# A change to a kernel

A Trainium2 kernel in Tile for eight cores. Each change is traced through the code before it is run; then its result is given, and at the end why.

## The inputs

From the reference program:

~~~python
kernel_name = 'mk_prb_d2_jaxref_r8_2454fa'
~~~

The reference program's inputs, by name, type and shape, before any split over the cores:

~~~text
L0_attn_x: bfloat16 [2, 1024, 128]
L0_attn_Wq: bfloat16 [128, 1024]
L0_attn_bq: bfloat16 [1024]
L0_attn_Wkv: bfloat16 [128, 256]
L0_attn_bkv: bfloat16 [256]
L0_attn_Wo: bfloat16 [1024, 128]
L0_ffn_router_w: bfloat16 [128, 14]
L0_ffn_w1: bfloat16 [14, 128, 256]
L0_ffn_b1: bfloat16 [14, 256]
L0_ffn_w2: bfloat16 [14, 256, 128]
L0_ffn_b2: bfloat16 [14, 128]
L1_attn_W_in: bfloat16 [128, 512]
L1_attn_W_delta: bfloat16 [256, 256]
L1_attn_b_delta: bfloat16 [256]
L1_attn_W_B: bfloat16 [256, 16]
L1_attn_W_C: bfloat16 [256, 16]
L1_attn_A_log: bfloat16 [256, 16]
L1_attn_D_param: bfloat16 [256]
L1_attn_W_out: bfloat16 [256, 128]
L1_ffn_gate_w: bfloat16 [8, 128]
L1_ffn_w1: bfloat16 [8, 512, 128]
L1_ffn_w2: bfloat16 [8, 128, 512]
~~~

## The kernel

This version passes the check below.

~~~python
import math
from contextlib import ExitStack
import numpy as np
import ml_dtypes
import concourse.bass as bass
from concourse import mybir
F32 = mybir.dt.float32
BF = mybir.dt.bfloat16
ALU = mybir.AluOpType
ACTF = mybir.ActivationFunctionType
AX = mybir.AxisListType
GROUPS = [list(range(8))]
ALL = ("core_a", "core_b", "hbm")
ORDERED = {mybir.EngineType.Activation, mybir.EngineType.DVE, mybir.EngineType.SP, mybir.EngineType.PE}
LNEXP = "natural_log_exp_and_others"
def input_shard_spec():
    return {
        "L0_attn_x": ("core_a", None, None),
        "L1_attn_W_delta": (None, ("core_b", "hbm")),
        "L1_attn_b_delta": (("core_b", "hbm"),),
        "L1_attn_A_log": (("core_b", "hbm"), None),
        "L1_attn_D_param": (("core_b", "hbm"),),
        "L1_ffn_w1": (ALL, None, None),
        "L1_ffn_w2": (ALL, None, None),
    }
def _tables():
    bf = ml_dtypes.bfloat16
    pos = np.arange(1024, dtype=np.float32)[:, None]
    inv = np.exp(-math.log(10000.0) * np.arange(0, 128, 2, dtype=np.float32) / 128)
    ang = pos * inv[None, :]
    pe = np.zeros((1024, 128), np.float32)
    pe[:, 0::2] = np.sin(ang)
    pe[:, 1::2] = np.cos(ang)
    peT = np.ascontiguousarray(pe.T)
    own = np.zeros((4, 128, 288), np.float32)
    for j in range(4):
        own[j, :, 0:256] = peT[:, j::4]
        own[j, :, 256:288] = np.arange(128)[:, None] <= 4 * np.arange(32)[None, :] + j
    mis = np.zeros((128, 248), np.float32)
    mis[:, 0:128] = np.eye(128)
    for d in range(8):
        mis[16 * d:16 * d + 16, 128 + 56 + d] = 1
    return dict(peT=peT.astype(bf), own=own.astype(bf), mis=mis.astype(bf))
def kernel(tc, ins, outs):
    nc = tc.nc
    T = {k: nc.inline_tensor(v, name="tab_" + k) for k, v in _tables().items()}
    V, S, G, PE = nc.vector, nc.scalar, nc.gpsimd, nc.tensor
    sy = nc.sync
    out = outs[0]
    cbd = [nc.dram_tensor(f"cbd{h}", [8 * 128], BF) for h in range(2)]
    ohd = nc.dram_tensor("ohd", [14 * 256], BF)
    with tc.tile_pool(name="w", bufs=1) as wp, tc.tile_pool(name="s", bufs=1) as sp, \
            tc.tile_pool(name="r", bufs=2) as rp, \
            tc.tile_pool(name="ps", bufs=5, space=bass.MemoryType.PSUM) as psp, \
            tc.tile_pool(name="pa", bufs=1, space=bass.MemoryType.PSUM) as pap:
        def ps(shape=(128, 512), dt=F32):
            return psp.tile(list(shape), dt, name="ps", tag="ps")
        main = ExitStack()
        main.enter_context(tc.block(name="main", schedule_with_timeline_sim=True))
        main.enter_context(tc.manual_schedule(engines=ORDERED))
        b_pe = PE.partition_id() // 4
        def table(name):
            tc.keep_in_program_order(S.preload_act_table_set(name))
        table(LNEXP)
        def load(name, shape, src, eng=None):
            t = wp.tile(list(shape), BF, name=name)
            (eng or sy).dma_start(out=t[:], in_=src)
            return t
        x = ins["L0_attn_x"]
        xk = wp.tile([128, 2, 4, 128], BF, name="xk")
        xkv = x[0, :, :].rearrange("(h p g) d -> h p g d", h=2, g=4)
        for h in range(2):
            sy.dma_start(out=xk[:, h, :, :], in_=xkv[h, :, :, :])
        mis = load("mis", (128, 248), T["mis"][:, :], S)
        rw = load("rw", (128, 14), ins["L0_ffn_router_w"][:, :], S)
        wkv = load("wkv", (128, 256), ins["L0_attn_Wkv"][:, :])
        wq = load("wq", (128, 1024), ins["L0_attn_Wq"][:, :])
        j_sy = sy.partition_id() % 4
        own = wp.tile([128, 288], BF, name="own")
        sy.dma_start(out=own[:], in_=T["own"][bass.ds(j_sy, 1), :, :])
        peT = load("peT", (128, 1024), T["peT"][:, :])
        w10 = load("w10", (128, 14, 256), ins["L0_ffn_w1"][:, :, :].rearrange("e d f -> d e f"))
        we1 = load("we1", (128, 4, 128), ins["L1_ffn_w1"][0, :, :].rearrange("(p c) d -> p c d", c=4))
        we2 = load("we2", (128, 512), ins["L1_ffn_w2"][0, :, :])
        bk = load("bk", (128, 1), ins["L0_attn_bkv"][0:128].rearrange("(d o) -> d o", o=1), G)
        bq = load("bq", (128, 8), ins["L0_attn_bq"][:].rearrange("(h d) -> d h", d=128), G)
        b1 = load("b1", (14, 256), ins["L0_ffn_b1"][:, :], G)
        b2 = load("b2", (14, 128), ins["L0_ffn_b2"][:, :], G)
        bv = load("bv", (128, 1), ins["L0_attn_bkv"][128:256].rearrange("(d o) -> d o", o=1), G)
        dpar = wp.tile([128, 1], BF, name="dpar")
        G.memset(dpar[:], 0.0)
        wout = wp.tile([128, 4, 128], BF, name="wout")
        wno = wp.tile([128, 2, 64], BF, name="wno")
        ident = mis[:, 0:128]
        mask = own[:, 256:288]
        eps = wp.tile([128, 1], F32, name="eps")
        V.memset(eps[:], 1e-5)
        nh = wp.tile([128, 1], F32, name="nh")
        V.memset(nh[:], -0.5)
        junk = wp.tile([128, 512], BF, name="junk")
        V.memset(junk[:], 0.0)
        warm = pap.tile([128, 512], F32, name="warm", tag="yp")
        for _ in range(8):
            PE.matmul(warm[:], lhsT=junk[:, 0:128], rhs=junk[:], start=True, stop=True)
        j_v = V.partition_id() % 4
        b_v = V.partition_id() // 4
        vv = sp.tile([128, 8, 132], BF, name="vv")
        V.memset(vv[:, :, 128:129], 1.0)
        identf = wp.tile([128, 128], F32, name="identf")
        G.tensor_copy(out=identf[:], in_=ident)
        rwf = sp.tile([128, 14], F32, name="rwf")
        G.tensor_copy(out=rwf[:], in_=rw[:])
        ohT = sp.tile([128, 256], BF, name="ohT")
        G.memset(ohT[:], 0.0)
        xo = sp.tile([128, 2, 128], BF, name="xo")
        bkf = sp.tile([128, 1], F32, name="bkf")
        G.tensor_copy(out=bkf[:], in_=bk[:])
        bvf = sp.tile([128, 1], F32, name="bvf")
        G.tensor_copy(out=bvf[:], in_=bv[:])
        bqf = sp.tile([128, 8], F32, name="bqf")
        G.tensor_copy(out=bqf[:], in_=bq[:])
        mvk = sp.tile([128, 2, 4, 2], F32, name="mvk")
        rsk = sp.tile([128, 2, 4], F32, name="rsk")
        kept = {}
        def once(name, shape, dt=F32):
            if name not in kept:
                kept[name] = sp.tile(shape, dt, name=name)
            return kept[name]
        def ln_stats(xs, mv, nm, gap=None):
            n = len(xs)
            st = once("st" + nm, [128, n, 6])
            for k in range(n):
                V.bn_stats(out=st[:, k, :], in_=xs[k])
            if gap:
                gap()
            for k in range(n):
                V.bn_aggr(out=mv[k], in_=st[:, k, :])
        def rstd_act(h):
            S.activation(out=rsk[:, h, :], in_=mvk[:, h, :, 1], func=ACTF.Ln, bias=eps[:, 0:1])
            S.activation(out=rsk[:, h, :], in_=rsk[:, h, :], func=ACTF.Exp, scale=-0.5)
        def ln_apply(o, xin, mean, rs, eng=V):
            eng.tensor_scalar(out=o, in0=xin, scalar1=mean, scalar2=rs, op0=ALU.subtract, op1=ALU.mult)
        xnk = sp.tile([128, 2, 4, 128], BF, name="xnk")
        xnT = sp.tile([128, 1024], BF, name="xnT")
        kT = sp.tile([128, 1024], BF, name="kT")
        xno = sp.tile([128, 2, 128], F32, name="xno")
        xnoTf = sp.tile([128, 2, 128], F32, name="xnoTf")
        xnoT = sp.tile([128, 256], BF, name="xnoT")
        def ln_norm(h, eng):
            for g in range(4):
                ln_apply(xnk[:, h, g, :], xk[:, h, g, :], mvk[:, h, g, 0:1], rsk[:, h, g:g + 1], eng)
        def ln_T(h):
            tp = ps((128, 4, 128), BF)
            for g in range(4):
                PE.transpose(tp[:, g, :], xnk[:, h, g, :], ident)
                if h == 0:
                    PE.matmul(warm[:, 0:128 if g < 3 else 512], lhsT=ident,
                              rhs=xnk[:, 0, 0 if g == 3 else g:g + 1, :].rearrange("p g d -> p (g d)"), start=True,
                              stop=True)
            o = xnT[:, h * 512:(h + 1) * 512].rearrange("d (p g) -> d g p", g=4)
            if h == 0:
                S.copy(out=o, in_=tp[:])
            else:
                V.tensor_copy(out=o, in_=tp[:])
        kps = {}
        def k_mm(h, eng):
            p = kps[h] = ps()
            sl = slice(h * 512, (h + 1) * 512)
            PE.matmul(p[:], lhsT=wkv[:, 0:128], rhs=xnT[:, sl], start=True, stop=eng is not S)
            if eng is S:
                PE.matmul(p[:], lhsT=ident, rhs=peT[:, sl], start=False, stop=True)
                S.activation(out=kT[:, sl], in_=p[:], func=ACTF.Identity, bias=bkf[:, 0:1])
        def k_out(h):
            sl = slice(h * 512, (h + 1) * 512)
            V.scalar_tensor_tensor(out=kT[:, sl], in0=kps[h][:], scalar=bkf[:, 0:1], in1=peT[:, sl], op0=ALU.add,
                                   op1=ALU.add)
        def v_mm(h):
            p = ps((128, 4, 128))
            for k in range(4):
                kb = 4 * h + k
                PE.matmul(p[:, k, :], lhsT=xnT[:, kb * 128:(kb + 1) * 128], rhs=wkv[:, 128:256], start=True, stop=True)
            S.copy(out=vv[:, 4 * h:4 * h + 4, 0:128], in_=p[:])
        qT = sp.tile([128, 8, 8, 32], BF, name="qT")
        def q_mm(hh, eng):
            p = ps((128, 2, 256))
            for k in range(2):
                h = hh * 2 + k
                PE.matmul(p[:, k, :], lhsT=wq[:, h * 128:(h + 1) * 128], rhs=xnoT[:], start=True, stop=eng is V)
                if eng is not V:
                    PE.matmul(p[:, k, :], lhsT=ident, rhs=own[:, 0:256], start=False, stop=True)
            for k in range(2):
                h = hh * 2 + k
                o = qT[:, h, :, :].rearrange("p g r -> p (g r)")
                if eng is V:
                    V.scalar_tensor_tensor(out=o, in0=p[:, k, :], scalar=bqf[:, h:h + 1], in1=own[:, 0:256],
                                           op0=ALU.add, op1=ALU.add)
                else:
                    S.activation(out=o, in_=p[:, k, :], func=ACTF.Identity, bias=bqf[:, h:h + 1])
        scale = 1.0 / math.sqrt(128)
        oT = sp.tile([128, 2, 8, 4, 32], BF, name="oT")
        zall = sp.tile([128, 4, 4], F32, name="zall")
        class Chunk:
            def __init__(self, c):
                self.c = c
                self.order = ([0, 1] if c > 1 else []) + [2 * c, 2 * c + 1] + list(range(2 if c > 1 else 0, 2 * c))
                self.left = {0: 0, 2: 0}
                for kb in self.order:
                    for blk in self.blocks(kb):
                        self.left[blk // 2 * 2] += 1
                self.seen = set()
                self.pend = []
                self.todo = list(self.order)
                self.oa = None
            def blocks(self, kb):
                return range(2 if kb == 2 * self.c + 1 else 0, 4)
            def score(self, n=1):
                c = self.c
                for _ in range(n):
                    kb = self.todo.pop(0)
                    off = 256 if kb == 2 * c + 1 else 0
                    p = ps()
                    PE.matmul(p[:, off:], lhsT=kT[:, kb * 128:(kb + 1) * 128],
                              rhs=qT[:, :, 2 * c + off // 256:2 * c + 2, :].rearrange("p h g r -> p g h r"),
                              start=True, stop=True)
                    pt = rp.tile([128, 512], BF, name="pt", tag="pt", bufs=8)
                    S.activation(out=pt[:, off:], in_=p[:, off:], func=ACTF.Exp, scale=scale)
                    if kb >= 2 * c:
                        v = pt[:, off:off + 256].rearrange("p (h r) -> p h r", h=8)
                        G.tensor_tensor(out=v, in0=v, in1=mask.unsqueeze(1).to_broadcast([128, 8, 32]), op=ALU.mult)
                    self.pend.append((kb, pt))
            def pv(self, n=1):
                if self.oa is None:
                    self.oa = pap.tile([128, 4, 256], F32, name="oa", tag="oa")
                for _ in range(n):
                    kb, pt = self.pend.pop(0)
                    for blk in self.blocks(kb):
                        bank = blk // 2 * 2
                        self.left[bank] -= 1
                        PE.matmul(self.oa[:, blk, 0:129], lhsT=pt[:, blk * 128:(blk + 1) * 128], rhs=vv[:, kb, 0:129],
                                  start=bank not in self.seen, stop=self.left[bank] == 0)
                        self.seen.add(bank)
            def norm(self):
                rz = rp.tile([128, 4, 1], F32, name="rz", tag="rz")
                V.reciprocal(out=rz[:], in_=self.oa[:, :, 128:129])
                self.on = rp.tile([128, 4, 128], BF, name="on", tag="on")
                V.tensor_tensor(out=self.on[:], in0=self.oa[:, :, 0:128], in1=rz[:].to_broadcast([128, 4, 128]),
                                op=ALU.mult)
                V.tensor_copy(out=zall[:, self.c, :], in_=self.oa[:, :, 128])
            def flip(self, eng=None):
                c = self.c
                p = ps((128, 4, 128), BF)
                for blk in range(4):
                    PE.transpose(p[:, blk, :], self.on[:, blk, :], ident)
                g0 = 2 * (c % 2)
                o = oT[:, c // 2, :, g0:g0 + 2, :].rearrange("p h g r -> p g h r")
                src = p[:].rearrange("p b (h r) -> p (b h) r", h=4).rearrange("p (g h) r -> p g h r", g=2)
                if eng is V:
                    for g in range(2):
                        V.tensor_scalar(out=o[:, g, :, :], in0=src[:, g, :, :], scalar1=bvf[:, 0:1], scalar2=None,
                                        op0=ALU.add)
                else:
                    S.activation(out=o, in_=src, func=ACTF.Identity, bias=bvf[:, 0:1])
        wr = sp.tile([128, 2], F32, name="wr")
        oh = sp.tile([128, 2, 14], F32, name="oh")
        ex = sp.tile([128, 2, 14], F32, name="ex")
        def route():
            lp = ps((128, 2, 14))
            for h in range(2):
                PE.matmul(lp[:, h, :], lhsT=xnoTf[:, h, :], rhs=rwf[:], start=h == 0, stop=h == 1)
            mx = sp.tile([128, 2, 1], F32, name="mx")
            V.reduce_max(out=mx[:], in_=lp[:], axis=AX.X)
            V.tensor_tensor(out=oh[:], in0=lp[:], in1=mx[:].to_broadcast([128, 2, 14]), op=ALU.is_ge)
            V.tensor_tensor(out=ex[:], in0=lp[:], in1=mx[:].to_broadcast([128, 2, 14]), op=ALU.subtract)
        def route_w():
            sm = sp.tile([128, 2], F32, name="sm")
            for h in range(2):
                S.activation(out=ex[:, h, :], in_=ex[:, h, :], func=ACTF.Exp, accum_out=sm[:, h:h + 1])
            return sm
        def route_T():
            op = ps((14, 2, 128))
            for h in range(2):
                PE.transpose(op[:, h, :], oh[:, h, :], identf[:])
            V.tensor_copy(out=ohT[0:14, :], in_=op[:].rearrange("p a b -> p (a b)"))
        msk = [sp.tile([128, 7, 256], BF, name=f"msk{k}") for k in range(2)]
        xm = [sp.tile([128, 7, 256], BF, name=f"xm{k}", tag=f"xm{k}") for k in range(2)]
        def load_msk(k):
            sy.dma_start(out=msk[k][:].rearrange("p e t -> p (e t)"),
                         in_=ohd[1792 * k:1792 * k + 1792].rearrange("(o f) -> o f", o=1).to_broadcast([128, 1792]))
        hid = []
        def masks_pe(e, n):
            p = ps((128, 2, 256))
            for k in range(n):
                PE.matmul(p[:, k, :], lhsT=mis[:, e + k:e + k + 1].to_broadcast([128, 128]), rhs=ohT[:], start=True,
                          stop=True)
            V.tensor_tensor(out=xm[0][:, e:e + n, :], in0=p[:, 0:n, :],
                            in1=xnoT[:].unsqueeze(1).to_broadcast([128, n, 256]), op=ALU.mult)
        def masks(k, lo, n):
            V.tensor_tensor(out=xm[k][:, lo:lo + n, :], in0=msk[k][:, lo:lo + n, :],
                            in1=xnoT[:].unsqueeze(1).to_broadcast([128, n, 256]), op=ALU.mult)
        def ffn0_in(e):
            if not hid:
                hid.append(pap.tile([128, 2, 256], F32, name="hid", tag="yp"))
            for c in range(2):
                PE.matmul(hid[0][:, c, :], lhsT=w10[:, e, c::2], rhs=xm[e // 7][:, e % 7, :], start=(e + c == 0),
                          stop=(e + c == 14))
        def ffn0_bias():
            for c in range(2):
                PE.matmul(hid[0][:, c, :], lhsT=b1[:, c::2], rhs=ohT[0:14, :], start=False, stop=False)
        gm = [[sp.tile([128, 14, 128], BF, name=f"gm{c}{h}") for h in range(2)] for c in range(2)]
        gt = sp.tile([128, 2, 256], BF, name="gt")
        def ffn0_act():
            S.activation(out=gt[:], in_=hid[0][:], func=ACTF.Gelu)
        def ffn0_mask(c, h, ks=(0, 1)):
            sl = slice(h * 128, (h + 1) * 128)
            for k in ks:
                V.tensor_tensor(out=gm[c][h][:, 7 * k:7 * k + 7, :], in0=msk[k][:, :, sl],
                                in1=gt[:, c, sl].unsqueeze(1).to_broadcast([128, 7, 128]), op=ALU.mult)
        x1 = sp.tile([128, 2, 128], F32, name="x1")
        xn1Tf = sp.tile([128, 2, 128], F32, name="xn1Tf")
        xw = [128, 129]
        xn1T = [sp.tile([128, xw[h]], BF, name=f"xn1T{h}") for h in range(2)]
        xall = [sp.tile([128, 8, xw[h]], BF, name=f"xall{h}") for h in range(2)]
        xas = {}
        sms = {}
        def x1_moe(h, c, es=range(14)):
            if c + es[0] == 0:
                xas[h] = pap.tile([128, 128], F32, name="xmoe", tag="yp")
            p = xas[h]
            for e in es:
                PE.matmul(p[:], lhsT=gm[c][h][:, e, :], rhs=w20[:, e, c, :], start=(e == 0 and c == 0), stop=False)
            if c + es[-1] == 14:
                PE.matmul(p[:], lhsT=ohT[0:14, h * 128:(h + 1) * 128], rhs=b2[:], start=False, stop=True)
        def x1_wo(h):
            pw = pap.tile([128, 128], F32, name="xwo", tag="oa") if h else ps((128, 128))
            for k in range(8):
                PE.matmul(pw[:], lhsT=oT[:, h, k, :, :].rearrange("p g r -> p (g r)"), rhs=wo[:, k, :],
                          start=(k == 0), stop=(k == 7))
            xa = rp.tile([128, 128], F32, name="xa", tag="xa")
            sms[h] = (xa, pw)
        def x1_sum(h, gap=None):
            xa, pw = sms[h]
            V.tensor_tensor(out=xa[:], in0=pw[:], in1=xo[:, h, :], op=ALU.add)
            if gap:
                gap()
            V.scalar_tensor_tensor(out=x1[:, h, :], in0=xas[h][:], scalar=wr[:, h:h + 1], in1=xa[:],
                                   op0=ALU.mult, op1=ALU.add)
        def x1_norm(h, between=None, gap=None):
            mv = once(f"mvx{h}", [128, 2])
            if gap:
                gap()
            ln_stats([x1[:, h, :]], [mv[:]], f"x{h}", gap)
            if gap:
                gap()
            rs = once(f"rsx{h}", [128, 1])
            V.tensor_scalar(out=rs[:], in0=mv[:, 1:2], scalar1=1e-5, scalar2=None, op0=ALU.add)
            G.tensor_tensor(out=rs[:], in0=rs[:], in1=nh[:], op=ALU.pow)
            if between:
                between()
            xn = rp.tile([128, 128], F32, name="xn1", tag="xn1")
            ln_apply(xn[:], x1[:, h, :], mv[:, 0:1], rs[:, 0:1])
            xas[h] = xn
        def x1_send(h):
            tp = ps((128, 128))
            PE.transpose(tp[:], xas[h][:], identf[:])
            if h == 0:
                V.tensor_copy(out=xn1T[h][:, 0:128], in_=tp[:])
            else:
                S.copy(out=xn1T[h][:, 0:128], in_=tp[:])
            with tc.collective(replica_groups=GROUPS, shared_outs=[xall[h][:]], sems=1) as cc:
                (recv,) = cc.sems
                cc.remote_dma_broadcast_einops(xall[h][:], xn1T[h][:], remote_sem=recv, repeat="R p f -> S p R f")
                cc.wait_inc(recv, 16, acquire=[xall[h][:]])
            S.copy(out=xn1Tf[:, h, :], in_=tp[:])
        zin = sp.tile([128, 16], F32, name="zin")
        ones = sp.tile([128, 1], BF, name="ones")
        G.memset(ones[:], 1.0)
        flag = sp.tile([1, 1], mybir.dt.int32, name="flag")
        def guard_count():
            z = zall[:].rearrange("p a b -> p (a b)")
            G.tensor_scalar(out=zin[:], in0=z, scalar1=1e-30, scalar2=None, op0=ALU.is_gt)
            V.scalar_tensor_tensor(out=zin[:], in0=z, scalar=1e30, in1=zin[:], op0=ALU.is_lt, op1=ALU.mult,
                                   accum_out=xn1T[1][:, 128:129])
        def guard_sum():
            p = ps((1, 8))
            PE.matmul(p[:], lhsT=ones[:], rhs=xall[1][:, :, 128], start=True, stop=True)
            bad = sp.tile([1, 8], F32, name="bad")
            tot = sp.tile([1, 1], F32, name="tot")
            S.activation(out=bad[:], in_=p[:], func=ACTF.Copy, scale=-1.0, bias=2048.0, accum_out=tot[:])
            S.copy(out=flag[:], in_=tot[:])
        def attention_by_max():
            mrow = rp.tile([128, 128], F32, name="xa", tag="xa")
            mbig = rp.tile([128, 128], F32, name="xn1", tag="xn1")
            mk = rp.tile([128, 4, 32], BF, name="mk", tag="mk")
            V.tensor_copy(out=mk[:], in_=mask.unsqueeze(1).to_broadcast([128, 4, 32]))
            mp = ps((128, 128), BF)
            PE.transpose(mp[:], mk[:].rearrange("p h r -> p (h r)"), ident)
            V.tensor_copy(out=mrow[:], in_=mp[:])
            V.tensor_scalar(out=mbig[:], in0=mrow[:], scalar1=1.0, scalar2=3e38, op0=ALU.subtract, op1=ALU.mult)
            for blk in range(8):
                nk = (blk + 1) * 128
                parts = [(lo, min(512, nk - lo)) for lo in range(0, nk, 512)]
                for hq in range(2):
                    qb = rp.tile([128, 4, 32], BF, name="mk", tag="mk")
                    V.tensor_copy(out=qb[:], in_=qT[:, 4 * hq:4 * hq + 4, blk, :])
                    m2 = rp.tile([128, 2], F32, name="m2", tag="m2")
                    sc = []
                    for k, (lo, n) in enumerate(parts):
                        p = ps()
                        PE.matmul(p[:, 0:n], lhsT=qb[:].rearrange("p h r -> p (h r)"), rhs=kT[:, lo:lo + n], start=True,
                                  stop=True)
                        t = rp.tile([128, 512], F32, name="th", tag="a", bufs=6)
                        V.tensor_copy(out=t[:, 0:n], in_=p[:, 0:n])
                        if lo + n == nk:
                            V.tensor_tensor(out=t[:, n - 128:n], in0=t[:, n - 128:n], in1=mrow[:], op=ALU.mult)
                            V.tensor_tensor(out=t[:, n - 128:n], in0=t[:, n - 128:n], in1=mbig[:], op=ALU.add)
                        V.reduce_max(out=m2[:, k:k + 1], in_=t[:, 0:n], axis=AX.X)
                        sc.append(t)
                    m = m2[:, 0:1]
                    if len(parts) == 2:
                        V.tensor_tensor(out=m, in0=m, in1=m2[:, 1:2], op=ALU.max)
                    o = ps((128, 132))
                    for k, (lo, n) in enumerate(parts):
                        V.tensor_scalar(out=sc[k][:, 0:n], in0=sc[k][:, 0:n], scalar1=m, scalar2=None, op0=ALU.subtract)
                        e = rp.tile([128, 512], BF, name="pt", tag="pt", bufs=8)
                        S.activation(out=e[:, 0:n], in_=sc[k][:, 0:n], func=ACTF.Exp, scale=scale)
                        ep = ps((128, 4, 128), BF)
                        for i in range(n // 128):
                            PE.transpose(ep[:, i, :], e[:, i * 128:(i + 1) * 128], ident)
                        et = rp.tile([128, 512], BF, name="pt", tag="pt", bufs=8)
                        V.tensor_copy(out=et[:, 0:n], in_=ep[:, 0:n // 128, :].rearrange("p a b -> p (a b)"))
                        for i in range(n // 128):
                            PE.matmul(o[:, 0:129], lhsT=et[:, i * 128:(i + 1) * 128], rhs=vv[:, lo // 128 + i, 0:129],
                                      start=(lo + i == 0), stop=(lo + (i + 1) * 128 == nk))
                    rz = rp.tile([128, 1], F32, name="sm1", tag="sm1")
                    V.reciprocal(out=rz[:], in_=o[:, 128:129])
                    w = rp.tile([128, 128], BF, name="mk", tag="mk")
                    V.tensor_scalar(out=w[:], in0=o[:, 0:128], scalar1=rz[:, 0:1], scalar2=None, op0=ALU.mult)
                    wp_ = ps((128, 128), BF)
                    PE.transpose(wp_[:], w[:], ident)
                    S.activation(out=oT[:, blk // 4, 4 * hq:4 * hq + 4, blk % 4, :],
                                 in_=wp_[:].rearrange("p (h r) -> p h r", h=4), func=ACTF.Identity, bias=bvf[:, 0:1])
        def again():
            for d in (st, m1, hts, xas, sms, gst):
                d.clear()
            attention_by_max()
            for h in range(2):
                x1_moe(h, 0)
                x1_moe(h, 1)
                x1_wo(h)
                x1_sum(h)
                x1_norm(h)
                x1_send(h)
                gate_a(h)
                gate_b(h)
                gate_c(h)
                gate_d(h)
                moe_in(h)
                moe_rep(h)
            for h in range(2):
                moe_xc(h)
                for e in range(8):
                    moe_l1(h, e)
                    moe_l2(h, e)
                pre_u(h)
                pre_uo(h)
                pre_delta(h)
                table("exp_and_others")
                pre_bc(h)
                pre_d1(h)
                pre_d(h)
                for i in range(8):
                    spread(h, i)
                    tile_a(h, i)
                    tile_b(h, i)
                    tile_scan(h, i)
                    if i:
                        tile_y(h, i - 1)
                tile_c(h, 7)
                tile_y(h, 7)
                mamba_out(h)
                final_mm(h)
                final_add(h)
        wall = sp.tile([128, 8, 1024], BF, name="wall")
        def expert_T():
            wtp = ps((128, 8, 128), BF)
            for c in range(4):
                PE.transpose(wtp[:, c, :], we1[:, c, :], ident)
            for c in range(4):
                PE.transpose(wtp[:, 4 + c, :], we2[:, c::4], ident)
            return wtp
        def send_experts(wtp):
            wt = sp.tile([128, 1024], BF, name="wt")
            wtpf = wtp[:].rearrange("p a b -> p (a b)")
            V.tensor_copy(out=wt[:], in_=wtpf)
            with tc.collective(replica_groups=GROUPS, shared_outs=[wall[:]], sems=1, stream="w") as cc:
                (recv,) = cc.sems
                cc.remote_dma_broadcast_einops(wall[:], wt[:], remote_sem=recv, repeat="R p f -> S p R f")
                cc.wait_inc(recv, 16, acquire=[wall[:]])
        nA = sp.tile([128, 8], F32, name="nA")
        winh = sp.tile([128, 256], BF, name="winh")
        wnoh = sp.tile([128, 2, 64], BF, name="wnoh")
        wbr = sp.tile([128, 2, 8, 16], BF, name="wbr")
        wcr = sp.tile([128, 2, 8, 16], BF, name="wcr")
        dD = sp.tile([128, 64], BF, name="dD")
        sel = sp.tile([64, 64, 16], BF, name="sel")
        self_ = sel[:].rearrange("p d n -> p (d n)")
        bdlf = sp.tile([64, 1], F32, name="bdlf")
        def ssm_consts():
            G.tensor_copy(out=bdlf[:], in_=bdl[:])
            S.activation(out=nA[:], in_=alog[:], func=ACTF.Exp)
            G.tensor_scalar(out=winh[:], in0=win[:], scalar1=0.5, scalar2=None, op0=ALU.mult)
            G.tensor_scalar(out=wnoh[:], in0=wno[:], scalar1=0.5, scalar2=None, op0=ALU.mult)
            G.tensor_copy(out=wbr[:], in_=wb[:].unsqueeze(2).to_broadcast([128, 2, 8, 16]))
            G.tensor_copy(out=wcr[:], in_=wc[:].unsqueeze(2).to_broadcast([128, 2, 8, 16]))
            G.tensor_tensor(out=dD[:], in0=mis[:, 0:64], in1=dpar[:, 0:1].to_broadcast([128, 64]), op=ALU.mult)
            G.tensor_scalar(out=nA[:], in0=nA[:], scalar1=-1.0, scalar2=None, op0=ALU.mult)
        G.tensor_copy(out=sel[:], in_=mis[0:64, 0:64].unsqueeze(2).to_broadcast([64, 64, 16]))
        st = {}
        def pre_u(h, mid=()):
            rhs = xall[h][:, :, 0:128].rearrange("p (b j) q -> p b q j", b=2)[:, bass.ds(b_pe, 1), :, :].rearrange(
                "p o q j -> p (o q) j")
            uT = rp.tile([128, 2, 512], BF, name="uT", tag="uT")
            uo = rp.tile([128, 512], BF, name="uo", tag="uo")
            if h == 1:
                table("silu_and_others")
            pm = []
            for c in range(3):
                p = ps()
                w = winh if h == 0 else win
                wn = wnoh if h == 0 else wno
                lw = w[:, c * 128:(c + 1) * 128] if c < 2 else wn[:].rearrange("p a b -> p (a b)")
                PE.matmul(p[:], lhsT=lw, rhs=rhs, start=True, stop=True)
                pm.append(p)
            o = [uT[:, 0, :], uT[:, 1, :], uo[:]]
            th = []
            for c in range(3):
                if h == 1:
                    S.activation(out=o[c], in_=pm[c][:], func=ACTF.Silu)
                else:
                    th.append(rp.tile([128, 512], F32, name="th", tag="a", bufs=6))
                    S.activation(out=th[c][:], in_=pm[c][:], func=ACTF.Tanh)
            for f in mid:
                f()
            if h == 0:
                def half(c):
                    V.scalar_tensor_tensor(out=o[c], in0=th[c][:], scalar=1.0, in1=pm[c][:], op0=ALU.add, op1=ALU.mult)
                half(0)
                half(1)
                st[h, "uo"] = lambda: half(2)
            table("softplus")
            st[h] = dict(uo=uo, uT=uT, hs={}, dr={})
        def pre_uo(h):
            if h == 0:
                st[h, "uo"]()
        def pre_delta(h, mid=None):
            s = st[h]
            pd = ps()
            for c in range(2):
                PE.matmul(pd[0:64, :], lhsT=wdl[:, c, :], rhs=s["uT"][:, c, :], start=(c == 0), stop=(c == 1))
            if mid:
                mid()
            s["dd"] = rp.tile([64, 2, 512], BF, name="dd", tag="dd")
            S.activation(out=s["dd"][:, 0, :], in_=pd[0:64, :], func=ACTF.Softplus, bias=bdlf[:, 0:1])
        def bc_mm(h):
            s = st[h]
            s["bc"] = rp.tile([128, 2, 512], BF, name="bc", tag="bc")
            s["bcp"] = p = ps()
            for c in range(2):
                PE.matmul(p[:], lhsT=wbr[:, c, :, :].rearrange("p a b -> p (a b)"), rhs=s["uT"][:, c, :],
                          start=(c == 0), stop=(c == 1))
        def bc_copy(h):
            V.tensor_copy(out=st[h]["bc"][:, 0, :], in_=st[h]["bcp"][:])
        def pre_bc(h, qs=(0, 1)):
            s = st[h]
            if "bc" not in s:
                s["bc"] = rp.tile([128, 2, 512], BF, name="bc", tag="bc")
            bc = s["bc"]
            for q in qs:
                w = (wbr, wcr)[q]
                p = ps()
                for c in range(2):
                    PE.matmul(p[:], lhsT=w[:, c, :, :].rearrange("p a b -> p (a b)"), rhs=s["uT"][:, c, :],
                              start=(c == 0), stop=(c == 1))
                S.copy(out=bc[:, q, :], in_=p[:])
        def pre_d1(h):
            s = st[h]
            V.tensor_tensor(out=s["dd"][:, 1, :], in0=s["dd"][:, 0, :], in1=s["uo"][0:64, :], op=ALU.mult)
        def spread(h, i, ks=(0, 1)):
            s = st[h]
            if i < 2:
                for k in ks:
                    p = ps()
                    PE.matmul(p[:], lhsT=self_[:, i * 128:(i + 1) * 128], rhs=s["dd"][:, k, :], start=True, stop=True)
                    if k == 0:
                        a = a_tile(i)
                        S.activation(out=a[:], in_=p[:], func=ACTF.Exp, scale=nA[:, i:i + 1])
                        s[i] = a
                    else:
                        s["dr"][i] = p
            else:
                dr = rp.tile([128, 2, 512], BF, name="dr", tag="drt", bufs=8)
                s["dr"][i] = dr
                sy.dma_start(out=dr[:], in_=s["dd"][8 * i:8 * i + 8, :, :].rearrange("d k t -> d (k t)").unsqueeze(
                    1).to_broadcast([8, 16, 1024]))
        def a_tile(i):
            if i < 6:
                return rp.tile([128, 512], F32, name="a", tag="a", bufs=6)
            return sp.tile([128, 512], F32, name="a", tag=f"xm{i - 6}")
        def pre_d(h):
            yp = pap.tile([128, 512], F32, name="yp", tag="yp")
            PE.matmul(yp[64:128, :], lhsT=dD[:], rhs=st[h]["uo"][:], start=True, stop=False)
            st[h]["yp"] = yp
        def tile_a(h, i):
            s = st[h]
            if i not in s:
                a = a_tile(i)
                S.activation(out=a[:], in_=s["dr"][i][:, 0, :], func=ACTF.Exp, scale=nA[:, i:i + 1])
                s[i] = a
        def tile_b(h, i):
            s = st[h]
            bb = rp.tile([128, 512], BF, name="bb", tag="bb", bufs=4)
            if i < 2:
                V.tensor_tensor(out=bb[:], in0=s["dr"][i][:], in1=s["bc"][:, 0, :], op=ALU.mult)
            else:
                G.tensor_tensor(out=bb[:], in0=s["dr"][i][:, 1, :], in1=s["bc"][:, 0, :], op=ALU.mult)
            s[i] = (s[i], bb)
        def tile_scan(h, i, mid=None):
            s = st[h]
            a, bb = s[i]
            hs = rp.tile([128, 512], BF, name="hs", tag="hs", bufs=9)
            V.tensor_tensor_scan(out=hs[:], data0=a[:], data1=bb[:],
                                 initial=0.0 if h == 0 else st[0]["hs"][i][:, 511:512], op0=ALU.mult, op1=ALU.add)
            s["hs"][i] = hs
            if mid:
                mid()
            if i:
                tile_c(h, i - 1)
        def tile_c(h, i):
            s = st[h]
            hc = rp.tile([128, 512], BF, name="hc", tag="hc", bufs=5)
            (G if i in (2, 4, 5, 6) else V).tensor_tensor(out=hc[:], in0=s["hs"][i][:], in1=s["bc"][:, 1, :], op=ALU.mult)
            s[i] = hc
        def busy(n, t=junk):
            w = ps()
            for _ in range(n):
                PE.matmul(w[:], lhsT=ident, rhs=t[:], start=True, stop=True)
        def tile_y(h, i, keep=0):
            if keep:
                busy(keep, st[h][i])
            PE.matmul(st[h]["yp"][64:128, :], lhsT=mis[:, 128 + 56 - 8 * i:128 + 120 - 8 * i], rhs=st[h][i][:],
                      start=False, stop=(i == 7))
        ys = [sp.tile([128, 8, 128], BF, name=f"ys{h}") for h in range(2)]
        yr = [sp.tile([128, 8, 128], BF, name=f"yr{h}") for h in range(2)]
        for h in range(2):
            G.memset(ys[h][64:128, :, :], 0.0)
        def mamba_out(h):
            s = st[h]
            V.tensor_tensor(out=ys[h][64:128, :, :].rearrange("p (b j) q -> p b q j", b=2)[:, bass.ds(b_v, 1), :, :].rearrange(
                "p o q j -> p (o q) j"),
                            in0=s["yp"][64:128, :].rearrange("p (q j) -> p q j", j=4),
                            in1=s["uo"][64:128, :].rearrange("p (q j) -> p q j", j=4), op=ALU.mult)
            with tc.collective(replica_groups=GROUPS, shared_outs=[yr[h][64:128, :, :]], sems=1) as cc:
                (recv,) = cc.sems
                inc = cc.remote_dma_broadcast_einops(yr[h][64:128, :, :], ys[h][64:128, :, :], remote_sem=recv,
                                                     rearrange="R P S F -> S P R F")
                cc.wait_inc(recv, inc, acquire=[yr[h][64:128, :, :]])
        cbT = [sp.tile([8, 128], BF, name=f"cbT{h}") for h in range(2)]
        cbr = [sp.tile([128, 8, 128], BF, name=f"cbr{h}") for h in range(2)]
        gwf = sp.tile([128, 8], F32, name="gwf")
        gst = {}
        def gate_w():
            gp = ps((128, 8), BF)
            PE.transpose(gp[:], gw[:], mis[0:8, 0:8])
            S.copy(out=gwf[:], in_=gp[:])
        def gate_a(h):
            lp = ps((128, 8))
            PE.matmul(lp[:], lhsT=xn1Tf[:, h, :], rhs=gwf[:], start=True, stop=True)
            lg = rp.tile([128, 8], F32, name="lg", tag="lg")
            S.copy(out=lg[:], in_=lp[:])
            gst[h] = lg
        def gate_ops(h):
            lg = gst[h]
            t8 = rp.tile([128, 8], F32, name="t8", tag="t8")
            ge = rp.tile([128, 8], F32, name="ge", tag="ge")
            sm = rp.tile([128, 1], F32, name="sm1", tag="sm1")
            V.max(out=t8[:], in_=lg[:])
            yield
            V.tensor_scalar(out=ge[:], in0=lg[:], scalar1=t8[:, 1:2], scalar2=None, op0=ALU.is_ge)
            yield
            V.tensor_scalar(out=lg[:], in0=lg[:], scalar1=t8[:, 0:1], scalar2=None, op0=ALU.subtract)
            S.activation(out=lg[:], in_=lg[:], func=ACTF.Exp)
            yield
            V.tensor_tensor(out=ge[:], in0=ge[:], in1=lg[:], op=ALU.mult)
            yield
            V.reduce_sum(out=sm[:], in_=ge[:], axis=AX.X)
            yield
            V.reciprocal(out=sm[:], in_=sm[:])
            yield
            V.tensor_scalar(out=ge[:], in0=ge[:], scalar1=sm[:, 0:1], scalar2=None, op0=ALU.mult)
            gst[h] = (ge, lg)
            yield
        def gate_b(h):
            gst[h, "ops"] = gate_ops(h)
            for _ in range(3):
                next(gst[h, "ops"])
        def gate(h):
            next(gst[h, "ops"])
        def gate_c(h):
            for _ in gst[h, "ops"]:
                pass
        def gate_d(h):
            op = ps((8, 128))
            PE.transpose(op[:], gst[h][0][:], identf[:])
            S.copy(out=cbT[h][:], in_=op[:])
        xc = [sp.tile([128, 8, 128], BF, name=f"xc{h}") for h in range(2)]
        def moe_in(h):
            sy.dma_start(out=cbd[h][:].rearrange("(e t) -> e t", e=8), in_=cbT[h][:])
        def moe_rep(h):
            sy.dma_start(out=cbr[h][:].rearrange("p e t -> p (e t)"),
                         in_=cbd[h][:].rearrange("(o f) -> o f", o=1).to_broadcast([128, 1024]))
        def moe_xc(h):
            V.tensor_tensor(out=xc[h][:], in0=cbr[h][:], in1=xn1T[h][:, 0:128].unsqueeze(1).to_broadcast([128, 8, 128]),
                            op=ALU.mult)
        m1 = {}
        hts = {}
        def moe_l1(h, e):
            p = ps((128, 4, 128))
            for c in range(4):
                PE.matmul(p[:, c, :], lhsT=wall[:, e, c * 128:(c + 1) * 128], rhs=xc[h][:, e, :], start=True, stop=True)
            ht = rp.tile([128, 4, 128], BF, name="ht", tag="ht", bufs=3)
            S.activation(out=ht[:], in_=p[:], func=ACTF.Relu)
            hts[h, e] = ht
        def moe_l2(h, e):
            if h not in m1:
                m1[h] = ps((128, 128))[:] if h else pap.tile([128, 4, 256], F32, name="m1", tag="oa")[:, 0, 0:128]
            for c in range(4):
                PE.matmul(m1[h], lhsT=hts[h, e][:, c, :], rhs=wall[:, e, 512 + c * 128:512 + (c + 1) * 128],
                          start=(e == 0 and c == 0), stop=False)
        on = sp.tile([128, 2, 128], BF, name="own_out")
        oall = [sp.tile([128, 8, 128], BF, name=f"oall{h}") for h in range(2)]
        ov = out[:, :, :].rearrange("b (h q j) d -> h q b j d", h=2, j=4)
        fin = {}
        def final_mm(h):
            for r in range(8):
                PE.matmul(m1[h], lhsT=yr[h][64:128, r, :], rhs=wout[64:128, r % 4, :], start=False, stop=(r == 7))
        def final_add(h):
            V.tensor_tensor(out=on[:, h, :], in0=m1[h], in1=x1[:, h, :], op=ALU.add)
            with tc.collective(replica_groups=GROUPS, shared_outs=[oall[h][:]], sems=1, stream="w") as cc:
                (recv,) = cc.sems
                cc.remote_dma_broadcast_einops(oall[h][:], on[:, h, :], remote_sem=recv, repeat="R p f -> S p R f")
                cc.wait_inc(recv, 16, acquire=[oall[h][:]])
            for b in range(2):
                (S if b * h else sy).dma_start(out=ov[h, :, b, :, :], in_=oall[h][:, 4 * b:4 * b + 4, :])
        def fill(n):
            w = pap.tile([128, 512], F32, name="warm", tag="yp")
            for _ in range(n):
                PE.matmul(w[:], lhsT=junk[:, 0:128], rhs=junk[:], start=True, stop=True)
        mvo = sp.tile([128, 2, 2], F32, name="mvo")
        rso = sp.tile([128, 2], F32, name="rso")
        for h in range(2):
            ln_stats([xk[:, h, g, :] for g in range(4)], [mvk[:, h, g, :] for g in range(4)], f"k{h}")
            rstd_act(h)
        V.tensor_copy(out=mvo[:], in_=mvk[:, :, bass.ds(j_v, 1), :].rearrange("p h o s -> p h (o s)"))
        ln_norm(0, V)
        ln_T(0)
        V.tensor_copy(out=rso[:], in_=rsk[:, :, bass.ds(j_v, 1)].rearrange("p h o -> p (h o)"))
        tpos = []
        for k in range(2):
            ln_apply(xno[:, k, :], xk[:, k, bass.ds(j_v, 1), :].rearrange("p o d -> p (o d)"), mvo[:, k, 0:1],
                     rso[:, k:k + 1])
            tpo = ps((128, 128))
            PE.transpose(tpo[:], xno[:, k, :], identf[:])
            tpos.append(tpo)
        PE.matmul(warm[:], lhsT=ident, rhs=xnk[:, 0, :, :].rearrange("p g d -> p (g d)"), start=True, stop=True)
        for k in range(2):
            V.tensor_copy(out=xnoTf[:, k, :], in_=tpos[k][:])
        for k in range(2):
            S.copy(out=xnoT[:, k * 128:(k + 1) * 128], in_=tpos[k][:])
        ln_norm(1, G)
        route()
        V.tensor_copy(out=xo[:], in_=xk[:, :, bass.ds(j_v, 1), :].rearrange("p h o d -> p h (o d)"))
        k_mm(0, S)
        route_T()
        sy.dma_start(out=ohd[:].rearrange("(e t) -> e t", e=14), in_=ohT[0:14, :])
        sy.dma_start(out=dpar[0:64, :], in_=ins["L1_attn_D_param"][:].rearrange("(d o) -> d o", o=1))
        win = load("win", (128, 256), ins["L1_attn_W_in"][:, 0:256])
        for k in range(2):
            sy.dma_start(out=wno[:, k, :], in_=ins["L1_attn_W_in"][:, bass.ds(j_sy * 64 + 256 * k, 64)])
        load_msk(1)
        load_msk(0)
        w20 = load("w20", (128, 14, 2, 128), ins["L0_ffn_w2"][:, :, :].rearrange("e (p c) d -> p e c d", c=2))
        wo = load("wo", (128, 8, 128), ins["L0_attn_Wo"][:, :].rearrange("(h d) e -> d h e", d=128))
        wdl = load("wdl", (128, 2, 64), ins["L1_attn_W_delta"][:, :].rearrange("(c k) m -> k c m", c=2))
        bdl = load("bdl", (64, 1), ins["L1_attn_b_delta"][:].rearrange("(d o) -> d o", o=1))
        wb = load("wb", (128, 2, 16), ins["L1_attn_W_B"][:, :].rearrange("(c k) m -> k c m", c=2))
        wc = load("wc", (128, 2, 16), ins["L1_attn_W_C"][:, :].rearrange("(c k) m -> k c m", c=2))
        alog = load("alog", (128, 8), ins["L1_attn_A_log"][:, :].rearrange("(i d) n -> (d n) i", i=8))
        sy.dma_start(out=wout[64:128, :, :], in_=ins["L1_attn_W_out"][:, :].rearrange("(j k) m -> k j m", j=4))
        gw = load("gw", (8, 128), ins["L1_ffn_gate_w"][:, :])
        c0, c1, c2, c3 = Chunk(0), Chunk(1), Chunk(2), Chunk(3)
        sm = route_w()
        q_mm(0, S)
        masks_pe(0, 2)
        masks_pe(2, 2)
        q_mm(1, V)
        masks_pe(4, 2)
        ffn0_in(0)
        ffn0_in(1)
        q_mm(2, S)
        masks_pe(6, 1)
        ffn0_in(2)
        ffn0_in(3)
        q_mm(3, V)
        v_mm(0)
        for e in range(4, 7):
            ffn0_in(e)
        ln_T(1)
        c0.score(2)
        c1.score(2)
        k_mm(1, None)
        ffn0_bias()
        V.reciprocal(out=wr[:], in_=sm[:])
        masks(1, 0, 3)
        masks(1, 3, 4)
        k_out(1)
        c1.score(1)
        ffn0_in(7)
        c1.score(1)
        table("gelu_and_others")
        ffn0_in(8)
        ffn0_in(9)
        c0.pv(2)
        c0.norm()
        for e in range(10, 14):
            ffn0_in(e)
        ffn0_act()
        table("exp_and_others")
        c1.pv(4)
        c0.flip()
        c2.score(2)
        ffn0_mask(0, 0)
        c1.norm()
        x1_moe(0, 0)
        ffn0_mask(1, 0)
        c1.flip()
        c2.score(1)
        x1_moe(0, 1)
        x1_wo(0)
        v_mm(1)
        c2.score(1)
        x1_sum(0)
        c2.score(2)
        c3.score(1)
        c2.pv(4)
        x1_norm(0, lambda: ffn0_mask(0, 1, (0,)))
        ffn0_mask(0, 1, (1,))
        c3.score(1)
        c2.pv(2)
        x1_send(0)
        c2.norm()
        c3.score(2)
        wtp = expert_T()
        c3.score(2)
        send_experts(wtp)
        ssm_consts()
        c2.flip(V)
        gate_w()
        c3.pv(2)
        c3.score(1)
        c3.pv(1)
        c3.score(1)
        ffn0_mask(1, 1)
        gate_a(0)
        def mid0():
            c3.pv(3)
            c3.pv(2)
            gate_b(0)
        pre_u(0, (mid0,))
        x1_moe(1, 0, range(7))
        c3.norm()
        pre_delta(0)
        table("exp_and_others")
        pre_uo(0)
        c3.flip(V)
        bc_mm(0)
        x1_moe(1, 0, range(7, 14))
        spread(0, 0, (0,))
        pre_d1(0)
        spread(0, 0, (1,))
        x1_moe(1, 1, range(7))
        for i in range(2, 8):
            spread(0, i)
        bc_copy(0)
        tile_b(0, 0)
        x1_moe(1, 1, range(7, 14))
        x1_wo(1)
        tile_a(0, 2)
        pre_bc(0, (1,))
        tile_scan(0, 0)
        x1_sum(1, lambda: gate(0))
        spread(0, 1)
        tile_a(0, 3)
        def rest0():
            tile_b(0, 1)
            gate_d(0)
            moe_in(0)
            moe_rep(0)
            tile_b(0, 2)
        x1_norm(1, rest0, lambda: gate(0))
        guard_count()
        x1_send(1)
        tile_a(0, 4)
        gate_a(1)
        tile_a(0, 5)
        gst[1, "ops"] = gate_ops(1)
        tile_b(0, 3)
        tile_b(0, 4)
        pre_d(0)
        busy(4)
        tile_a(0, 6)
        tile_scan(0, 1)
        gate(1)
        tile_b(0, 5)
        gate(1)
        gate(1)
        tile_a(0, 7)
        tile_scan(0, 2)
        tile_b(0, 6)
        tile_b(0, 7)
        pre_u(1)
        tile_scan(0, 3, lambda: gate(1))
        tile_y(0, 0)
        gate(1)
        pre_delta(1)
        gate(1)
        pre_bc(1)
        tile_scan(0, 4)
        moe_xc(0)
        gate(1)
        gate_d(1)
        moe_in(1)
        moe_l1(0, 0)
        table("exp_and_others")
        tile_y(0, 1)
        tile_y(0, 2)
        busy(4)
        tile_scan(0, 5)
        tile_scan(0, 6)
        pre_d1(1)
        for i in range(2, 5):
            spread(1, i)
        moe_rep(1)
        for i in range(5, 8):
            spread(1, i)
        spread(1, 0)
        spread(1, 1)
        tile_y(0, 3)
        moe_l2(0, 0)
        tile_scan(0, 7)
        moe_l1(0, 1)
        moe_l1(0, 2)
        moe_l2(0, 1)
        tile_a(1, 2)
        tile_b(1, 2)
        tile_y(0, 4)
        moe_l1(0, 3)
        moe_l2(0, 2)
        tile_b(1, 0)
        tile_b(1, 1)
        tile_c(0, 7)
        moe_l1(0, 4)
        moe_l2(0, 3)
        tile_scan(1, 0)
        tile_a(1, 3)
        tile_b(1, 3)
        tile_y(0, 5)
        tile_y(0, 6)
        moe_l1(0, 5)
        moe_l2(0, 4)
        tile_y(0, 7)
        steps = [(0, 6), (0, 7)] + [(1, e) for e in range(8)]
        l2 = [(0, 5)]
        def moe_step():
            if steps:
                moe_l1(*steps[0])
                l2.append(steps.pop(0))
            if len(l2) > 1 or (l2 and not steps):
                moe_l2(*l2.pop(0))
        for i in range(1, 8):
            if i < 5:
                tile_a(1, i + 3)
                tile_b(1, i + 3)
            if i == 2:
                pre_d(1)
            if i > 2:
                tile_y(1, i - 3)
            if i < 6:
                moe_step()
            tile_scan(1, i)
            if i < 5:
                moe_step()
            if i == 1:
                mamba_out(0)
                moe_xc(1)
            if i == 5:
                final_mm(0)
        tile_c(1, 7)
        tile_y(1, 5)
        tile_y(1, 6)
        tile_y(1, 7)
        final_add(0)
        mamba_out(1)
        while l2 or steps:
            moe_step()
        guard_sum()
        final_mm(1)
        final_add(1)
        main.close()
        fv = nc.values_load(flag[0:1, 0:1], min_val=0, max_val=16384)
        with tc.If(fv > 0):
            again()
~~~

## The check

Each version is built for the chip and then run in the instruction-level simulator with its race detector on. The run must end, and the outputs must be finite and agree with the reference within bounds. A version can fail by a data race, a semaphore race, a deadlock, NaN or inf, wrong values, a read of memory that it has not written, or a refusal by the build. The simulator fills memory that was never written with NaN and refuses most reads of bytes that still belong to an earlier tile. Tile gives a tile its slot at its first write; tiles of one tag take their slots in the order in which the code first writes them, while other ready work may be reordered; a deadlock over slots is found when the kernel is built.

## Change 1, to the kernel above

~~~diff
--- before.py
+++ after.py
@@ -281,7 +281,7 @@
             for h in range(2):
                 PE.transpose(op[:, h, :], oh[:, h, :], identf[:])
             V.tensor_copy(out=ohT[0:14, :], in_=op[:].rearrange("p a b -> p (a b)"))
-        msk = [sp.tile([128, 7, 256], BF, name=f"msk{k}") for k in range(2)]
+        msk = [sp.tile([128, 7, 256], BF, name=f"msk{k}", tag=f"msk{k}") for k in range(2)]
         xm = [sp.tile([128, 7, 256], BF, name=f"xm{k}", tag=f"xm{k}") for k in range(2)]
         def load_msk(k):
             sy.dma_start(out=msk[k][:].rearrange("p e t -> p (e t)"),
@@ -618,7 +618,10 @@
                 s[i] = a
         def tile_b(h, i):
             s = st[h]
-            bb = rp.tile([128, 512], BF, name="bb", tag="bb", bufs=4)
+            if i < 6:
+                bb = rp.tile([128, 512], BF, name="bb", tag="bb", bufs=4)
+            else:
+                bb = sp.tile([128, 512], BF, name="bb", tag=f"msk{i - 6}")
             if i < 2:
                 V.tensor_tensor(out=bb[:], in0=s["dr"][i][:], in1=s["bc"][:, 0, :], op=ALU.mult)
             else:
@@ -638,7 +641,7 @@
         def tile_c(h, i):
             s = st[h]
             hc = rp.tile([128, 512], BF, name="hc", tag="hc", bufs=5)
-            (G if i in (2, 4, 5, 6) else V).tensor_tensor(out=hc[:], in0=s["hs"][i][:], in1=s["bc"][:, 1, :], op=ALU.mult)
+            (G if i in (2, 4, 5, 6) or (h, i) in ((0, 7), (1, 1)) else V).tensor_tensor(out=hc[:], in0=s["hs"][i][:], in1=s["bc"][:, 1, :], op=ALU.mult)
             s[i] = hc
         def busy(n, t=junk):
             w = ps()
@@ -958,28 +961,26 @@
         moe_l2(0, 0)
         tile_scan(0, 7)
         moe_l1(0, 1)
+        tile_y(0, 4)
+        tile_y(0, 5)
+        tile_a(1, 2)
+        tile_b(1, 2)
         moe_l1(0, 2)
         moe_l2(0, 1)
-        tile_a(1, 2)
-        tile_b(1, 2)
-        tile_y(0, 4)
-        moe_l1(0, 3)
-        moe_l2(0, 2)
+        tile_y(0, 6)
         tile_b(1, 0)
         tile_b(1, 1)
         tile_c(0, 7)
+        tile_a(1, 3)
+        moe_l1(0, 3)
+        moe_l2(0, 2)
+        tile_y(0, 7)
+        tile_scan(1, 0)
+        tile_b(1, 3)
         moe_l1(0, 4)
         moe_l2(0, 3)
-        tile_scan(1, 0)
-        tile_a(1, 3)
-        tile_b(1, 3)
-        tile_y(0, 5)
-        tile_y(0, 6)
-        moe_l1(0, 5)
-        moe_l2(0, 4)
-        tile_y(0, 7)
-        steps = [(0, 6), (0, 7)] + [(1, e) for e in range(8)]
-        l2 = [(0, 5)]
+        steps = [(0, 5), (0, 6), (0, 7)] + [(1, e) for e in range(8)]
+        l2 = [(0, 4)]
         def moe_step():
             if steps:
                 moe_l1(*steps[0])
@@ -990,16 +991,17 @@
             if i < 5:
                 tile_a(1, i + 3)
                 tile_b(1, i + 3)
-            if i == 2:
+            if i == 3:
                 pre_d(1)
-            if i > 2:
+                tile_y(1, 0)
+            if i > 3:
                 tile_y(1, i - 3)
             if i < 6:
                 moe_step()
             tile_scan(1, i)
             if i < 5:
                 moe_step()
-            if i == 1:
+            if i == 2:
                 mamba_out(0)
                 moe_xc(1)
             if i == 5:
~~~

### Trace

1. The hunks, in order.
 - `msk[k]` gains tags `msk0` and `msk1` in pool `s` (one buffer each).
 - `tile_b` keeps tag `bb` (4 buffers) for i < 6; i = 6 and 7 take a [128, 512] BF tile from `msk0` and `msk1`.
 - `tile_c` moves (0,7) and (1,1) from V to G.
 - The straight-line part before the last loop reorders `tile_y(0, 4..7)`, `tile_a`, `tile_b`, `tile_scan(1, 0)` and the `moe_l1`/`moe_l2` calls. `moe_l1(0, 5)` and `moe_l2(0, 4)` leave it.
 - `steps` now starts at (0,5) and has 11 entries; `l2` starts at [(0,4)].
 - In the loop, `pre_d(1)` moves from i = 2 to i = 3 and is followed by `tile_y(1, 0)`; the general `tile_y` condition becomes i > 3; `mamba_out(0)` and `moe_xc(1)` move from i = 1 to i = 2.

2. Tag `msk`: could a new `bb` overwrite a mask still needed? The mask tile is [128, 7, 256] BF, 3584 bytes per partition. The new tile takes 1024 bytes, so the slot does not grow. The readers of `msk` are `masks(1, 0, 3)`, `masks(1, 3, 4)` and the `ffn0_mask` calls, the last being `ffn0_mask(1, 1)`, before `pre_u(0, ...)`. The first new writer is `tile_b(0, 6)`, far later. Tile makes that first write wait for the release of the old tile, and every reader is earlier on V. `again()` calls `x1_moe`, which reads `gm`, not `msk`. Nothing is lost here.

3. Slot cycles through `msk0` and `msk1`: `tile_b(1, 6)` is issued at i = 3 and needs the tile of (0,6) released by `tile_scan(0, 6)`, which precedes the loop. `tile_b(1, 7)` at i = 4 needs `tile_scan(0, 7)`, also before the loop. No instruction ahead of those scans depends on the new tiles.

4. Tag `bb`, four slots: (0,0) to (0,3) fill them. (0,4) needs scan (0,0), and (0,5) needs scan (0,1). Then (1,2), (1,0), (1,1), (1,3) need scans (0,2) to (0,5). All of those stand earlier on V than `tile_b(1, 0)`. In the loop, (1,4) at i = 1 can take what scan (1,0) frees. Even if it took the slot of (1,2), V would reach `tile_scan(1, 2)` without needing (1,4). (1,5) at i = 2 is used first by scan (1,5). No cycle.

5. Tag `hc`, five slots: does the later `tile_y(1, 0)` starve it? `tile_y(0, 7)` now precedes `tile_scan(1, 0)`, so all tiles of half 0 have their PE reader before the loop. `tile_c(1, 0)` to `(1, 4)` occupy five slots through i = 5. `tile_c(1, 5)` at i = 6 needs `tile_y(1, 0)`, issued at i = 3; `tile_c(1, 6)` needs `tile_y(1, 1)` at i = 4; `tile_c(1, 7)` needs `tile_y(1, 2)` at i = 5. The y calls cover 0 at i = 3, 1 to 4 at i = 4 to 7, and 5 to 7 after the loop, each once. This holds.

6. `tile_c` on G for (0,7) and (1,1): `hs`, `bc` and `hc` are all SBUF BF tiles, so the rule of the Trainium skill's PSUM page that GpSimd cannot touch PSUM is respected. The waits on `tile_scan(0, 7)` and `tile_y(0, 7)` are dependencies that Tile tracks.

7. PSUM tag `yp`: `pre_d(1)` allocates the single buffer, and the previous tile's last reader is `mamba_out(0)`. That is now at i = 2 on V, and `pre_d(1)` is at i = 3 on PE, so the order of reader and next writer is kept. `tile_y(0, 7)` with `stop=(i == 7)` comes before `mamba_out(0)`. Accumulation in `yp` starts with `pre_d(1)` and only then takes `tile_y(1, 0)`.

8. The moe pipeline by hand. Before the loop, `moe_l1` runs for (0,0) to (0,4) and `moe_l2` for (0,0) to (0,3), leaving `l2 = [(0, 4)]`, which agrees. `ht` has three buffers and at most two are alive.
 - i = 1: the step before the scan does l1 (0,5) and l2 (0,4); the step after does l1 (0,6) and l2 (0,5).
 - i = 2: the step before does l1 (0,7) and l2 (0,6). After `tile_scan(1, 2)`, `if i < 5: moe_step()` pops (1,0), calling `moe_l1(1, 0)`, then l2 (0,7).
 - Only after that comes `if i == 2: mamba_out(0)` and `moe_xc(1)`.

9. Does `moe_l1(1, 0)` need what `moe_xc(1)` writes? It runs `PE.matmul(p[:, c, :], lhsT=wall[:, e, ...], rhs=xc[h][:, e, :], ...)` with h = 1 and e = 0, so it reads `xc[1][:, 0, :]`. The tile `xc1` is made once by `sp.tile`, with no memset. Its only writer is `moe_xc(1)`, through `V.tensor_tensor(out=xc[h][:], ...)`. No earlier call of `moe_xc(1)` exists in the main flow: the straight-line code calls only `moe_xc(0)`, and `again()` comes after `main.close()`.

10. Could the scheduler place the write first? Dependencies are taken in program order, so at the read there is no earlier write to depend on, and the later write becomes one that follows the read. PE and V also keep program order under `manual_schedule(engines=ORDERED)`. In the version before, `steps` began at (0,6): i = 1 consumed (0,6) and (0,7), `moe_xc(1)` followed at i = 1, and (1,0) came at i = 2. The change lengthened `steps` by one and delayed `moe_xc(1)` by one trip; two moe steps fit in that trip, so (1,0) now lies one step ahead of its input.

11. Remaining places: `final_mm(0)` at i = 5 needs l2 (0,7), done at i = 2. After the loop `while l2 or steps` drains half 1 before `final_mm(1)`. Neither fails.

12. Weighing: the tag, slot and engine changes close. The read of `xc[1][:, 0, :]` before its only write happens on every schedule. The tile has not even had its first write, so it has no slot with data of its own. Whatever is met there is unwritten memory, and NaN in half 1 would only be its consequence. The forecast is failure by a read of memory never written.

Verdict before the run: it reads memory that it has not written, or goes out of bounds (chance of passing: 3 in 100).

### Result

The version read memory that it had not written, or went out of bounds.

~~~text
concourse.bass_interp.WorkerFailure: Worker process crashed during simulation: 1 (exit code 1), 2 (exit code 1), 3 (exit code 1), 4 (exit code 1), 5 (exit code 1), 6 (exit code 1), 7 (exit code 1), 8 (exit code 1)
Worker 1 raised RuntimeError: Attempt to read data for sbuf tensor xc1_241 (id: 86) accessed memory that's uninitialized
(The other workers' errors are in this exception's `raised`, and on stderr.)
~~~

## Trying a fix

Steps 8 to 10 of the trace found it: the message's `xc1_241` is `xc[1]`, read by `moe_l1(1, 0)` at i = 2 ahead of `moe_xc(1)`. The repair must put that write first; moving the i = 2 block before the second `moe_step()` keeps both calls in their new trip.

~~~diff
--- before.py
+++ after.py
@@ -1000,9 +1000,9 @@
                 moe_step()
             tile_scan(1, i)
-            if i < 5:
-                moe_step()
             if i == 2:
                 mamba_out(0)
                 moe_xc(1)
+            if i < 5:
+                moe_step()
             if i == 5:
                 final_mm(0)
~~~

`moe_xc(1)` now precedes the first half-1 `moe_l1`, so the read has its writer. The first step of i = 2 takes only (0,7). `moe_step` issues nothing on V, so the order within V, PE and Activation stays the same. PE now waits there for V, whose `mamba_out(0)` needs only the earlier `tile_y(0, 7)`, so no cycle arises. A fault hidden in the new slot sharing or Pool work is the remaining, small risk. Chance of passing: 88 in 100.

The patched version passed the check.

The run confirms that `xc[1]` is written before half 1's first expert reads it; the patched version was not run on a chip. The patch cures the fault and undoes no line of the change. That (1,0) now waits for `moe_xc(1)` is required by the data and is no extra order. By the code, moving `moe_xc(1)` alone back to i = 1 would also put the write first; that was not run. The forecast's "needs only the earlier `tile_y(0, 7)`" is false: `mamba_out(0)` also reads `in1=s["uo"][64:128, :]`. No hunk was tested alone.

## Why change 1 failed

The message names only the tensor, and the order of the code gives the rest: Tile draws dependencies from program order, so a write that the code places after a read follows it on every schedule. Before the change, trip 1 emptied half 0's entries and ended with `moe_xc(1)`, so half 1's entries came after their input.

A chip would be harmed too, by the code: expert 0's part of half 1 would be computed from whatever those SBUF bytes held.

The trace in hindsight. The forecast was right, and steps 8 to 10 decided it. Recounted, `steps` has 3 + 8 = 11 entries, the mask tile is 7 × 256 × 2 = 3584 bytes, and the `hc` and `tile_y` trips agree. None of the deciding steps rested on left-out lines. The NaN that step 12 named as a consequence was not reached, because the simulator refused the read itself. The patched version keeps the mask tags, the engine moves and the `pre_d(1)` delay, so the conclusions of steps 2 to 7 agree with its pass, though no hunk was tested alone.

To carry over. When a work list drained inside a loop gains an entry, or the producer of its later entries moves to another trip, count the pops up to the producer's line and confirm that the first dependent entry is popped after it.
